# A change to a kernel

A Trainium2 kernel in raw Bass. Each change is traced through the code before it is run; then its result is given, and at the end why.

## The inputs

From the reference program:

~~~python
kernel_name = 'mk_gnn_resnorm_d4_gnn_r8_2c1adf'
~~~

The reference program's inputs, by name, type and shape:

~~~text
x: float32 [6250, 128]
src: int32 [106250]
dst: int32 [106250]
edge_attr_128: float32 [106250, 128]
edge_type_4: int32 [106250]
edge_weight: float32 [106250]
L0_gnn_u: float32 [64, 128]
L0_gnn_W1a: float32 [256, 256]
L0_gnn_b1a: float32 [256]
L0_gnn_W1b: float32 [256, 128]
L0_gnn_b1b: float32 [128]
L0_gnn_W2a: float32 [384, 256]
L0_gnn_b2a: float32 [256]
L0_gnn_W2b: float32 [256, 128]
L0_gnn_b2b: float32 [128]
L1_gnn_W: float32 [128, 128]
L1_gnn_b: float32 [128]
L1_gnn_Wr: float32 [128, 128]
L1_gnn_br: float32 [128]
L1_gnn_gamma: float32 [128]
L1_gnn_beta: float32 [128]
L2_gnn_W: float32 [128, 128]
L2_gnn_b: float32 [128]
L3_gnn_W1: float32 [4, 128, 128]
L3_gnn_root1: float32 [128, 128]
L3_gnn_b1: float32 [128]
L3_gnn_W2: float32 [4, 128, 128]
L3_gnn_root2: float32 [128, 128]
L3_gnn_b2: float32 [128]
~~~

## The kernel

This version passes the check below. Parts that the changes do not touch are left out, as marked.

~~~python
from contextlib import ExitStack
import numpy as np
import concourse.bass as bass
from concourse import mybir
P = 128
N = 6250
E = 106250
F = 128
HID = 256
RELS = 4
U = 4
GE = U * P
# ... lines 13 to 17 left out
BODY = 2 * SLOTS
# ... lines 19 to 25 left out
AW = 36
# ... lines 27 to 33 left out
CT = 5
CH = CT * P
CHUNKS = -(-N // (2 * CH)) * 2
NP = CHUNKS * CH
NT = NP // P
FRONT = NP - N
WINDOWS = -(-NP // WIN)
SUB = CH // 2
BT = 2
BLK = BT * P
# ... lines 44 to 46 left out
PAIR_WIN = 72
ACC = NP + PAIR_WIN
PRIME_BANK = 2
# ... lines 50 to 54 left out
LATE, LATE_HOTS, LATE_BANKS, LATE_LAG, NODE_LAG = 4, 4, 2, 2, 5
# ... lines 56 to 61 left out
RHI = NT // RANGES
CW = RELS * TW
PIECES = 3
D_UNITS = len(D_PAIRS) * 2 * RANGES
TAKES = D_UNITS * U + D_UNITS // RANGES
UNIT_AT = {PERIOD * (k // (2 * RANGES)) + k % (2 * RANGES): k for k in range(D_UNITS + 1)}
PRIME_PAIR = 4
# ... lines 69 to 75 stand in the diff
X_EVERY, X_FIRST, X_N = 25, 26, 4
X_PAIRS = range(X_FIRST, PAIRS, X_EVERY)
# ... lines 78 to 84 left out
A_BANKS = ((0, 13), (13, 26), (26, 38), (38, 50))
A_CODES, A_STAGES = 2, 2
A_PARTS = ((0, 9, 0), (9, 17, 1), (17, 25, 2), (25, 34, 0), (34, 42, 1), (42, 50, 2))
# ... lines 88 to 90 left out
UNITS = [[k for k in range(BLKS) if it * BODY + (HEAD if it else 0) < LIMIT[k] <= (it + 1) * BODY + HEAD] for it in range(WIDE)]
# ... lines 92 to 100 left out
def gnn(nc, x_rows, x_cols, src, dst, first, etype, eweight, ea_cols, W1a, b1a, b2b, biases, weights, out):
    with ExitStack() as ctx:
        def sb(name, shape, dt=F32):
            return ctx.enter_context(nc.sbuf_tensor(name, shape, dt))
        def sem(name):
            return ctx.enter_context(nc.semaphore(name))
        def sems(name, n):
            return [sem(f"{name}{i}") for i in range(n)]
        tables = [nc.dram_tensor("table_pre", [NP, HID], F32).ap(),
                  nc.dram_tensor("table_gcn", [NP, F], F32).ap(),
# ... lines 111 to 117 stand in the diff
        rest = acc[:, 1, 0:NP]
        X = sb("X", [P, NT, F])
# ... lines 120 to 129 left out
        ident = sb("ident", [P, P])
        iota = sb("iota", [P, P])
# ... lines 132 to 141 stand in the diff
        w_both = sb("w_both", [P, 2 * HID + weights.shape[1]])
        w1a = w_both[:, 0:2 * HID].rearrange("p (c n) -> p c n", c=2)
        w_all = w_both[:, 2 * HID:]
        def weight(at, parts, n):
            return w_all[:, at:at + parts * n].rearrange("p (c n) -> p c n", c=parts)
        w1b, w2a, w2b = weight(0, 2, F), weight(256, 3, HID), weight(1024, 2, F)
# ... lines 148 to 152 left out
        b1a_row = sb("b1a_row", [P, HID])
        b2b_row = sb("b2b_row", [P, F])
        c2 = sb("c2", [P, 2])
        stat = sb("stat", [P, 32])
        MINL, MAXL, SLOW, FAST, STEP, WOFF, EPSC, NMEAN, SSQ, VAR, RSTD, SCALE, SHIFT, WMIN, WMAX, WNEG, RNDS, STDB, WMAXP, WNEGP, UNTIL, DEV = range(22)
        roundsi = sb("roundsi", [1, 2], I32)
        hist = sb("hist", [P, NT])
        dsc = sb("dsc", [P, NT])
        dtmp = sb("dtmp", [P, NT])
        node_deg, node_some = sb("node_deg", [P, NP // P]), sb("node_some", [P, NP // P])
        bn = sb("bn", [P, 2, CT, 6])
# ... lines 164 to 172 left out
            sb(f"row_{x}", [P, NT]) for x in ("mean", "half", "var", "std", "rstd", "shift"))
        work = sb("work", [P, 12800])
        def view(at, *shape):
            size = int(np.prod(shape))
            names = "abc"[:len(shape)]
            return work[:, at:at + size].rearrange(
                f"p ({' '.join(names)}) -> p {' '.join(names)}", **dict(zip(names, shape)))
# ... lines 180 to 202 left out
        late_lo = sb("late_lo", [P, 2, U * PIECES, P], BF16)
# ... lines 204 to 209 left out
        kept = nc.dram_tensor("kept", [D_UNITS, P, U * RHI * CW], F32).ap()
# ... lines 211 to 256 left out
        b_w = view(4864, BLK)
        b_mean = view(5120, BLK)
        b_sum = view(5376, BT, F)
        b_rel = view(5632, BT, RELS * F)
        b_rels = [b_rel, view(6656, BT, RELS * F)]
        b_bn = view(6912, 2, CH)
        b1_xT, b1_u, b1_v, b1_w, b1_mean = (view(3840 + i * 2 * BLK, 2, BLK) for i in range(5))
# ... lines 264 to 276 stand in the diff
        A_BANKS_AT = (6, 7)
        D_BANKS = (6, 7)
        s_idx, s_idx2, s_param, s_weight = sem("s_idx"), sem("s_idx2"), sem("s_param"), sem("s_weight")
        s_const, s_ident, s_prep, s_vote, s_marks = sem("s_const"), sem("s_ident"), sem("s_prep"), sem("s_vote"), sem("s_marks")
        s_codes = sem("s_codes")
        s_acc, s_sources = sem("s_acc"), sem("s_sources")
        s_rounds = sem("s_rounds")
        gate = sem("gate")
# ... lines 285 to 289 left out
        slow_hot, slow_seg, slow_added = sem("slow_hot"), sem("slow_seg"), sem("slow_added")
        setup_step = sem("setup_step")
        pass_done, acc_zero, cleared = sem("pass_done"), sem("acc_zero"), sem("cleared")
        table_stored = [sems(f"table{p}_stored", (4, 2, 1, 2, 1)[p]) for p in range(5)]
        STORED = [None, (16 * CHUNKS // 2,) * 2, (16 * CHUNKS,), (16 * (BLKS - 2), 32), (16 * BLKS,)]
        ea_ready = sems("ea_ready", EAS)
        code_ready, a_filled, a_taken = sem("code_ready"), sem("a_filled"), sem("a_taken")
        a_stored, x_ready = sems("a_stored", A_STAGES), sems("x_ready", 2)
        wide_gathered = sems("wide_gathered", S)
        wide_hot, wide_seg, wide_added = sem("wide_hot"), sem("wide_seg"), sem("wide_added")
        late_gathered = sems("late_gathered", LATE)
        late_ones, late_ready, late_seg, late_added = sem("late_ones"), sem("late_ready"), sem("late_seg"), sem("late_added")
        a_ready, a_used = sems("a_ready", 3), sem("a_used")
# ... lines 303 to 312 stand in the diff
            for k in range(CHUNKS):
                body(k, k % 2, k == CHUNKS - 1)
        def blocks(eng, body):
            for k in range(BLKS):
                body(k, k == BLKS - 1)
        def bcols(k):
            return bass.ds(k * BLK, BLK)
        def X_rows(k):
            return X[:, bass.ds(k * BT, BT), :]
        def later(k, n):
            return not isinstance(k, int) or k >= n
        def quads(eng, body, between=None):
            for j in range(2):
                body(j, j + 2, 1)
            if between:
                between()
            with eng.Fori(0, STEPS) as it:
                for j in range(4):
                    body(it * 4 + (j + 2), j, it + (1 if j < 2 else 2))
        STEPS = (CHUNKS - 2) // 4
        USES = (STEPS, STEPS, STEPS + 1, STEPS + 1)
        def cols(k, sub=None):
            return bass.ds(k * CH, CH) if sub is None else bass.ds(k * CH + sub * SUB, SUB)
        def node_rows(table, k):
            return table.rearrange("(t p) c -> p t c", p=P)[:, bass.ds(k * CT, CT), :]
# ... lines 338 to 344 stand in the diff
            def load(k, slot, use):
                sp.wait_ge(y_done, k + 1)
                sp.sem_inc(gate, 1)
                sp.dma_start(xT0[:, slot, :], x_cols[:, cols(k)]).then_inc(xT0_ready[slot], 16)
            quads(sp, load)
        def start_act_loads(act):
# ... lines 351 to 355 left out
            act.dma_start(by_pair(staging_x), in_extra(dst[0:1, :]).rearrange("o d s -> (o d) s").partition_broadcast(P)
                          ).then_inc(s_idx, 16)
        def start_act_sources(act):
            act.dma_start(srci[:, :], src[:, 0:TILES]).then_inc(s_idx2, 16)
            act.dma_start(reli[:, 0:TILES], etype).then_inc(s_idx2, 16)
# ... lines 361 to 398 stand in the diff
            pool.memset(ones_b[:, :], 1.0).then_inc(s_const, 1)
            pool.memset(zeros_b[:, :], 0.0).then_inc(s_const, 1)
            pool.memset(stat[:, EPSC:EPSC + 1], EPS).then_inc(s_const, 1)
            pool.memset(basei[:, :], 0).then_inc(s_const, 1)
            for u in range(U):
                pool.memset(mid[:, u:u + 1], A_OFF[u] + A_WIDE[u] - 1 - A_MID).then_inc(s_const, 1)
            pool.iota(staging_d[:, P:P + GROUPS], pattern=[[1, GROUPS]], base=1, channel_multiplier=0).then_inc(s_const, 1)
            pool.iota(staging_d[:, 512:513], pattern=[[0, 1]], base=BLK, channel_multiplier=BLK).then_inc(s_const, 1)
            pool.iota(codef[:, :].bitcast(I32), pattern=[[1, TILES]], base=0, channel_multiplier=0).then_inc(s_const, 1)
# ... lines 408 to 430 stand in the diff
            done(dve, dve.tensor_copy(count[:, :], staging_d[:, P:P + GROUPS]))
            done(dve, dve.tensor_copy(bound[:, :], staging_d[:, 512:513]))
# ... lines 433 to 485 left out
        def start_dve_rounds(dve):
            dve.wait_ge(s_marks, 3)
            done(dve, dve.tensor_scalar(stat[:, SLOW:SLOW + 1], stat[:, SLOW:SLOW + 1], 0.0, None, ALU.is_gt))
            done(dve, dve.tensor_scalar(stat[:, FAST:FAST + 1], stat[:, SLOW:SLOW + 1], -1.0, 1.0, ALU.mult, ALU.add))
            done(dve, dve.tensor_scalar(stat[:, STEP:STEP + 1], stat[:, SLOW:SLOW + 1], float(WIN), None, ALU.mult))
            done(dve, dve.tensor_scalar(stat[:, RNDS:RNDS + 1], stat[:, SLOW:SLOW + 1], float(WINDOWS), 1.0, ALU.mult, ALU.add))
            done(dve, dve.tensor_copy(roundsi[:, 0:1], stat[0:1, RNDS:RNDS + 1]))
            dve.tensor_scalar(roundsi[:, 1:2], stat[0:1, RNDS:RNDS + 1], -1.0, None, ALU.add).then_inc(s_rounds, 1)
# ... lines 494 to 512 left out
        def fetch(pool, p, g, into, landed, skipped=0):
# ... lines 514 to 616 left out
        def load_bases(dve, it, slots=BASES):
# ... lines 618 to 642 left out
        def accumulate(dve, at, n, q, ago=0):
# ... lines 644 to 656 left out
        def slow0_dve(dve, r, it):
# ... lines 658 to 660 left out
            for q in range(BODY):
                if q == BASES:
                    at = at + load_bases(dve, it * BODY + BASES)
                slot = q % SLOTS0
# ... lines 665 to 671 left out
                there = acc[:, 0:3, bass.ds(at[q], WIN)]
                dve.wait_ge(slow0_seg, n + q + (1 + SLOTS0))
                dve.wait_ge(slow0_added, n + q + PRIME_BANK)
                dve.tensor_tensor(there, there, bank[4 + q % 2][:, 0:3 * WIN].rearrange("p (c w) -> p c w", c=3), ALU.add
                                  ).then_inc(slow0_added, 1)
# ... lines 677 to 686 stand in the diff
                for q in range(BODY):
                    if q == BASES:
                        at = at + load_bases(dve, n + BASES)
                    slot = q % SLOTS0
                    if (q - HOTS) % BODY in DENSE:
                        d = DENSE.index((q - HOTS) % BODY) - (0 if q >= HOTS else D)
                        dve.wait_ge(a_filled, it * D * 4 + (d + 1 + A_CODES) * 4)
                    one_hot(dve, n + q, n + q, q)
                    if it or q >= LAG:
                        accumulate(dve, at[q], n, q, LAG - q)
                    for h in range(2):
                        g = gat0[:, slot, 2 * h:2 * h + 2, :].rearrange("p u c -> p (u c)")
                        dve.wait_ge(gathered[slot], (it * 2 + (q // SLOTS0 + 1)) * 16 * U - padded(n + q) * 16)
                        dve.wait_ge(pre_done, (n + q) * 2 + h + 1 + 2 * EAS)
                        dve.tensor_tensor(g, g, bank[q % 2 * 2 + h][:, :], ALU.add).then_inc(pre_added, 1)
                    if q in DENSE:
                        codes(dve, n + q, it * D + DENSE.index(q), DENSE.index(q))
# ... lines 704 to 715 stand in the diff
            for q in range(LAG):
                accumulate(dve, at[q], GROUPS, q, LAG - q)
            dve.wait_ge(accumulated, GROUPS + PRIME_BANK)
            dve.sem_inc(pass_done, 1)
        LAST_AGGS = [AGG_AT[g] for g in AGG_AT if g >= GROUPS]
        FILLED_AT = {k: (g // BODY * D + sum(q < g % BODY for q in DENSE)) for g, k in AGG_AT.items()}
# ... lines 722 to 733 left out
        def pass0_pe(pe, before):
# ... lines 735 to 740 left out
            def pre(m, n, q, h, landed=ea_ready, summed=pre_added, done=pre_done, ring=EAS):
                slot = q % ring
# ... lines 743 to 750 left out
            def segment_sum(n, q, last=True):
# ... lines 752 to 755 left out
                into = bank[4 + q % 2]
# ... lines 757 to 770 left out
            def fill(d, q, b):
                j = DENSE.index(q)
                lo, hi = A_BANKS[b]
# ... lines 774 to 778 left out
                into = bank[A_BANKS_AT[b % 2]][:, 0:(hi - lo) * AW].rearrange("p (h w) -> p h w", w=AW)
# ... lines 780 to 793 left out
            def body(it):
                n = it * BODY
                for q in range(BODY):
                    dense = q - 1 in DENSE
                    more_pre = n + q + LAG < GROUPS
                    if dense:
                        fill(it * D, q - 1, 0)
                    if more_pre:
                        pre(it, n, q + LAG, 0)
                    if dense:
                        fill(it * D, q - 1, 1)
                    segment_sum(n + q, q)
                    if n + q in AGG_AT:
                        block_agg(pe, AGG_AT[n + q])
                    if dense:
                        fill(it * D, q - 1, 2)
                    if more_pre:
                        pre(it, n, q + LAG, 1)
                    if dense:
                        fill(it * D, q - 1, 3)
# ... lines 814 to 821 left out
            for it in range(ITERS0):
                body(it)
        def pass0_act(act, before):
            start_act_params(act)
            act.sem_inc(a_taken, 2)
            act.preload_act_table(ACT.Relu)
            act.wait_ge(s_param, PARAMS)
            act.wait_ge(s_ident, 1)
            act.activation(b1b_diag, ident[:, :], ACT.Copy, scale=bias[:, B1B:B1B + 1]).then_inc(n0_kept, 1)
            def take(it, q, b):
                j = DENSE.index(q)
                d = it * D + j
                lo, hi = A_BANKS[b]
# ... lines 835 to 839 left out
            def relu(n, q, summed, done):
# ... lines 841 to 844 left out
            with act.If(before > 0):
                with act.Fori(0, before) as r:
                    with act.Fori(0, ITERS0) as it:
                        for q in range(BODY):
                            relu((r * ITERS0 + it) * BODY, q, slow0_sum, slow0_relu)
                slow0_done(act, before)
            for it in range(ITERS0):
                for q in range(BODY):
                    if q - 2 in DENSE:
# ... lines 854 to 859 stand in the diff
                        take(it, q - 2, 2)
                        take(it, q - 2, 3)
        LAST_KEPT = [AGG_AT[g] for g in AGG_AT if g + 1 >= GROUPS]
        def keep_agg(act, k):
            act.wait_ge(n0_agg, k + 1)
            act.activation(acc[:, 1, bcols(k)], agg_of(k), ACT.Copy).then_inc(n0_kept, 1)
# ... lines 866 to 875 left out
        def degree_moves(sp, part):
            lo, hi, at = (0, FIRST_CHUNKS * CH, slice(0, FIRST_CHUNKS * CT)) if part == 0 else (
# ... lines 878 to 899 left out
        def pass0_sp(sp, before):
# ... lines 901 to 922 left out
            for g in range(GROUPS + A_LAG):
# ... lines 924 to 927 left out
                if g >= A_LAG and (g - A_LAG) % BODY in DENSE:
# ... lines 929 to 936 stand in the diff
            else:
# ... lines 938 to 1038 left out
        def wide_pe(pe, p, before, node):
# ... lines 1040 to 1055 left out
            def dense(step, i):
                lo, hi, slot = A_PARTS[i]
# ... lines 1058 to 1314 left out
        def unit_use(pe, p, k):
# ... lines 1316 to 1322 left out
            rows = X if p == 3 else h1
# ... lines 1324 to 1341 left out
        def norm_root(act, step, root, k, s, tiles):
            act.wait_ge(step, k * 4 + 2)
            act.activation(std[:, s, 0:tiles], mv[:, s, 0:tiles, 1], ACT.Sqrt, bias=stat[:, EPSC:EPSC + 1]).then_inc(root, 1)
# ... lines 1345 to 1351 left out
        def x_row(t):
            return X[:, bass.ds(t, 1), :].rearrange("p o f -> p (o f)")
        x3_high, x3_rest, x3_mid, x3_low = (sem(f"x3_{x}") for x in ("high", "rest", "mid", "low"))
# ... lines 1355 to 1357 left out
        def split_high(eng, k, of):
            for own, x in tile_runs(k):
                ins = eng.activation(x[:, :, 0, :], of[:, own, :], ACT.Copy)
            return ins
        def split_rest(eng, k, of, to):
            for own, x in tile_runs(k):
                ins = eng.tensor_tensor(to[:, own, :], of[:, own, :], x[:, :, 0, :], ALU.subtract)
            return ins
        def split_mid(eng, k, of):
            for own, x in tile_runs(k):
                ins = eng.activation(x[:, :, 1, :], of[:, own, :], ACT.Copy)
            return ins
        def split_low(eng, k, of):
            for own, x in tile_runs(k):
                ins = eng.tensor_tensor(x[:, :, 2, :], of[:, own, :], x[:, :, 1, :], ALU.subtract)
            return ins
        def node0_sp(sp):
            sp.wait_ge(pass_done, 1)
            for s in a_stored:
                sp.wait_ge(s, ITERS0 * (D // A_STAGES) * 16 + 16)
# ... lines 1378 to 1390 stand in the diff
            sp.sem_inc(gate, 1)
            sp.dma_start(mean_bias.rearrange("(p o) -> p o", o=1), bias[:, MB:MB + 1]).then_inc(s_mean, 16)
            sp.wait_ge(s_mean, 16)
            sp.sem_inc(gate, 1)
            sp.dma_start(mean_row[:, :], mean_bias.partition_broadcast(P)).then_inc(s_mean, 16)
        def a_load(sp, it, i):
            lo, hi, slot = A_PARTS[i]
# ... lines 1398 to 1419 left out
                    a_load(sp, it, i)
        def node0_pool(pool):
# ... lines 1422 to 1441 stand in the diff
            pe.wait_ge(s_ident, 1)
            pe.wait_ge(pass_done, 1)
            pe.wait_ge(a_taken, ITERS0 * D * 4 + 2)
            for c in range(2):
                mm = pe.matmul(bank[7][:, c:c + 1], w2a[:, 2, c * F:(c + 1) * F], bias[:, U0:U0 + 1], start=True, stop=True)
# ... lines 1447 to 1456 stand in the diff
                    for sub in range(2):
                        mm = pe.matmul(bank[hid_bank(k, c, sub)][:, 0:SUB], w2a[:, 1, c * F:(c + 1) * F],
# ... lines 1459 to 1465 stand in the diff
                pe.wait_ge(n0_relu, k * 4 + 4)
                if not last:
                    own_part(k + 1, 1)
                if later(k, 1):
# ... lines 1470 to 1483 stand in the diff
            chunks(pe, body)
        def hid_bank(k, c, sub):
            return sub + (4 if c else 2 if k % 2 == 0 else 0)
        def node0_act(act):
            def scaled(k, s):
                act.wait_ge(n0_step, k * 4 + 4)
                if later(k, 2):
                    act.wait_ge(table_stored[1][s], (k - s) * 8)
                act.sem_inc(gate, 1)
                for j in range(CT):
                    t = k * CT + j
                    ins = act.activation(rows[:, s, j, :], x_row(t), ACT.Copy, scale=dsc[:, bass.ds(t, 1)])
                ins.then_inc(n0_rows, 1)
            def high(k, s):
                act.wait_ge(n0_rows, k + 1)
                act.wait_ge(n0_aggT, min(k + 2, CHUNKS) * 2)
# ... lines 1500 to 1506 stand in the diff
                    for sub in range(2):
                        act.activation(h2T[:, s, c * CH + sub * SUB:c * CH + (sub + 1) * SUB],
                                       bank[hid_bank(k, c, sub)][:, 0:SUB], ACT.Relu, bias=c2[:, c:c + 1]).then_inc(n0_relu, 1)
                if later(k, 1):
                    norm_root(act, n0_step, n0_root, k - 1, 1 - s, CT)
                if k == 0:
                    by_row()
                if k == 2:
                    give_row()
                if k == 3:
# ... lines 1517 to 1532 stand in the diff
            take_row, by_row, give_row, spread = degree_moves(act, 1)
            take_row()
            act.preload_act_table(ACT.Sqrt)
            act.wait_ge(n0_dsc, 1)
            act.activation(dtmp[:, :], dsc[:, :], ACT.Sqrt).then_inc(n0_dsc, 1)
            act.wait_ge(n0_dsc, 3)
            chunks(act, body)
        def node0_dve(dve):
            def mean_of(k, s):
                dve.wait_ge(n0_kept, 1 + -(-(k + 1) * CH // BLK))
                dve.wait_ge(n0_spread, 16 * SPREADS + 16 * (k == FIRST_CHUNKS))
                if later(k, 2):
                    dve.wait_ge(n0_hid, 2 * (k - 1))
                for sub in range(2):
                    dve.tensor_tensor(aggT[:, s, sub * SUB:(sub + 1) * SUB], acc[:, 1, cols(k, sub)], acc[:, 2, cols(k, sub)],
                                      ALU.mult).then_inc(n0_aggT, 1)
            def applied(k, s):
# ... lines 1550 to 1560 stand in the diff
                if k == 1:
# ... lines 1562 to 1573 stand in the diff
                dve.wait_ge(n0_sum, k * 2 + 2)
# ... lines 1575 to 1608 stand in the diff
                    act.wait_ge(n1_res, k - 1)
                act.activation(b1_xT[:, k % 2, :], bank[0][:, 0:BLK], ACT.Copy).then_inc(n1_xT, 1)
                act.wait_ge(n1_res, k + 1)
                if k >= 2:
                    act.wait_ge(n1_y, k - 1)
                act.activation(b1_u[:, k % 2, :], bank[1][:, 0:BLK], ACT.Relu, bias=bias[:, GBR:GBR + 1]).then_inc(n1_u, 1)
# ... lines 1615 to 1617 left out
            for k in range(BLKS):
                if k + 2 < BLKS:
                    spread(k + 2)
                act.wait_ge(n1_mm, k + 1)
                if k >= 2:
                    act.wait_ge(n1_y, k - 1)
                act.activation(b1_v[:, k % 2, :], bank[2][:, 0:BLK], ACT.Relu, bias=bias[:, GB:GB + 1]).then_inc(n1_relu, 1)
                if k + 1 < BLKS:
                    residual(k + 1)
# ... lines 1627 to 1640 stand in the diff
        def node1_res(pe, k):
            if k >= BLKS:
                return
            pe.wait_ge(n1_xT, k + 1)
            if k:
                pe.wait_ge(n1_u, k)
            pe.matmul(bank[1][:, 0:BLK], w_res[:, :], b1_xT[:, k % 2, :], start=True, stop=True).then_inc(n1_res, 1)
        def node1_mm(pe, k):
            pe.wait_ge(n1_mean, k + 1)
            if k:
                pe.wait_ge(n1_relu, k)
            pe.matmul(bank[2][:, 0:BLK], w_gcn[:, :], b1_mean[:, k % 2, :], start=True, stop=True).then_inc(n1_mm, 1)
        def node1_mean(dve, k):
# ... lines 1654 to 1661 stand in the diff
            dve.wait_ge(n1_u, k + 1)
            dve.wait_ge(n1_relu, k + 1)
            dve.tensor_tensor(rest[:, bcols(k)], b1_u[:, k % 2, :], b1_v[:, k % 2, :], ALU.add).then_inc(n1_y, 1)
            dve.wait_ge(n1_y, k + 1)
            skip = 0 if k else FRONT
            dve.bn_stats(bn_y[:, k, :], rest[:, k * BLK + skip:(k + 1) * BLK]).then_inc(n1_bn, 1)
# ... lines 1668 to 1687 left out
        def batch_norm_dve(dve):
# ... lines 1689 to 1707 left out
            def body(k, s, last):
                dve.wait_ge(m_turn, k + 1)
                for t0, n, b in TILES_BACK[s]:
                    x = X[:, bass.ds(k * CT + t0, n), :]
                    dve.tensor_tensor(x, bank[b][:, 0:n * F].rearrange("p (t f) -> p t f", f=F), x, ALU.add).then_inc(m_sum, 1)
                if later(k, 1):
                    rows_stats(k - 1)
                if last:
                    rows_stats(k)
# ... lines 1717 to 1720 left out
            def done(ins):
                n[0] += 1
                ins.then_inc(m_step, 1)
                dve.wait_ge(m_step, n[0])
# ... lines 1725 to 1740 left out
            def low(k):
                dve.wait_ge(x3_mid, CHUNKS + k + 1)
                split_low(dve, k, split2[:, k % 2, :, :]).then_inc(x3_low, 1)
# ... lines 1744 to 1753 left out
        def batch_norm_act(act):
# ... lines 1755 to 1757 left out
            def body(k, s, last):
                if later(k, 2):
                    act.wait_ge(m_turn, k - 1)
                    act.sem_inc(gate, 1)
                act.activation(b_bn[:, s, :], rest[:, cols(k)], ACT.Identity, bias=stat[:, SHIFT:SHIFT + 1],
                               scale=stat[:, SCALE:SCALE + 1]).then_inc(m_u, 1)
# ... lines 1764 to 1767 left out
            def apply(k, s, last):
                for t in range(ON_DVE, CT):
                    t = k * CT + t
                    ins = act.activation(x_row(t), x_row(t), ACT.Identity, bias=row_shift[:, bass.ds(t, 1)],
                                         scale=row_rstd[:, bass.ds(t, 1)])
# ... lines 1773 to 1784 left out
        def batch_norm_pe(pe):
            def body(k, s, last):
                pe.wait_ge(m_u, k + 1)
                if later(k, 2):
                    pe.wait_ge(m_sum, k * 2 - 2)
                for t0, n, b in TILES_BACK[s]:
                    for j in range(n):
                        mm = pe.transpose(bank[b][:, j * P:(j + 1) * P], b_bn[:, s, (t0 + j) * P:(t0 + j + 1) * P], ident[:, :])
                mm.then_inc(m_turn, 1)
# ... lines 1794 to 1809 left out
        rel_xT, rel_root_mm, rel_mm, rel_emptied = (sem(f"rel_{x}") for x in ("xT", "root_mm", "mm", "emptied"))
# ... lines 1811 to 1871 left out
            sem(f"n2_{x}") for x in ("mm", "min", "exp", "u", "z", "sum", "step", "root", "turn2"))
# ... lines 1873 to 2164 left out
            late_pe(pe, 3, before, node3_pe_at)
            late_pe(pe, 4, before, node4_pe_at)
# ... lines 2167 to 2173 stand in the diff
            node0_dve(dve)
            wide_dve(dve, 1, before, node1_dve)
# ... lines 2176 to 2215 left out
~~~

## The check

Each version is built for the chip and then run in the instruction-level simulator with its race detector on. The run must end, and the outputs must be finite and agree with the reference within bounds. A version can fail by a data race, a semaphore race, a deadlock, NaN or inf, wrong values, a read of memory that it has not written, or a refusal by the build. The simulator fills memory that was never written with NaN and refuses most reads of bytes that still belong to an earlier tile.

## Change 1, to the kernel above

~~~diff
--- before.py
+++ after.py
@@ -69,7 +69,6 @@
 PADDED = TILES - -(-E // P)
 EARLY = 2
 FIRST_CHUNKS = CHUNKS - 1
-BIASED = 3
 SPREADS = 3
 INV_AT = LIMIT[-(-FIRST_CHUNKS * CH // BLK) - 1] + LAG + EAS + 3
 AGG_AT = {next(g for g in range(GROUPS + SLOTS) if g % SLOTS == SLOTS - 1 and g > LIMIT[k]): k for k in range(BLKS)}
@@ -111,7 +110,7 @@
                   nc.dram_tensor("table_mean", [NP, F], F32).ap(),
                   nc.dram_tensor("table_rel1", [NP * RELS, F], F32).ap(),
                   nc.dram_tensor("table_rel2", [NP * RELS, F], F32).ap()]
-        deg_row, inv_row = (nc.dram_tensor(x, [NP], F32).ap() for x in ("deg_row", "inv_row"))
+        deg_row, inv_row, rs_row = (nc.dram_tensor(x, [NP], F32).ap() for x in ("deg_row", "inv_row", "rs_row"))
         mean_bias = nc.dram_tensor("mean_bias", [F], F32).ap()
         adj = nc.dram_tensor("adj", [WIDE * D, P, NT * AW], FP16).ap()
         acc = sb("acc", [P, 3, ACC])
@@ -132,10 +131,8 @@
         iota_b = sb("iota_b", [P, P], BF16)
         ones_b = sb("ones_b", [P, P], BF16)
         zeros_b = sb("zeros_b", [P, P], BF16)
-        ones = sb("ones", [P, P])
         mid = sb("mid", [P, U])
         inv_nt = sb("inv_nt", [P, NT])
-        rs_nt = sb("rs_nt", [P, NT])
         mean_row = sb("mean_row", [P, F])
         b1b_diag = mean_row[:, :]
         more = sb("more", [P, 2 * SPLITS * F // 2])
@@ -264,13 +261,18 @@
         u_z, u_min = view(3840, UNIT, F), view(4608, UNIT, F)
         u_xT = view(5376, BLK)
         aggT = view(3840, 2, CH)
-        xT = view(5120, 2, CH)
+        xT = view(0, 4, CH)
+        low_rows = view(5120, 2, CT, F)
         h2T = view(6400, 2, 2 * CH)
         xT0 = view(5120, 4, CH)
         pre_rows = view(0, 4, CT, HID)
         xb = view(8960, 2, CH)
         tsum = view(10240, 2, CT, F)
         rows = view(11520, 2, CT, F)
+        parts = late_lo[:, 0, :, :].rearrange("p a c -> p (a c)")
+        b1a_parts, b1a_mid = parts[:, 0:HID], parts[:, HID:2 * HID]
+        pick, b2b_parts, b2b_mid = (parts[:, 2 * HID + i * P:2 * HID + (i + 1) * P] for i in range(3))
+        b1a_rest, b2b_rest = parts[:, 1024:1024 + 2 * HID].bitcast(F32), parts[:, 1024:1024 + 2 * P].bitcast(F32)
         staging_d = view(10240, TILES).bitcast(I32)
         staging_c = view(11072, GROUPS).bitcast(I32)
         bank = [ctx.enter_context(nc.psum_tensor(f"bank{i}", [P, 512], F32)) for i in range(8)]
@@ -303,10 +305,9 @@
         x_taken, x_used, x_summed = (sem(f"x_{x}") for x in ("taken", "used", "summed"))
         s_mean = sem("s_mean")
         pre_done, pre_added, relu_done = sem("pre_done"), sem("pre_added"), sem("relu_done")
-        (n0_agg, n0_kept, n0_aggT, n0_hid, n0_relu, n0_out, n0_step, n0_root, n0_rows, n0_c2, n0_dsc, n0_sum, n0_x) = (
-            sem(f"n0_{x}") for x in ("agg", "kept", "aggT", "hid", "relu", "out", "step", "root", "rows", "c2", "dsc", "sum", "x"))
+        (n0_agg, n0_kept, n0_aggT, n0_hid, n0_relu, n0_out, n0_step, n0_root, n0_rows, n0_c2, n0_dsc, n0_sum, n0_b2b) = (
+            sem(f"n0_{x}") for x in ("agg", "kept", "aggT", "hid", "relu", "out", "step", "root", "rows", "c2", "dsc", "sum", "b2b"))
         n0_inv, n0_row, n0_spread = (sem(f"n0_{x}") for x in ("inv", "row_moved", "spread"))
-        n0_xT = sems("n0_xT", 2)
         n0_inv_nt = sem("n0_inv_nt")
         block = ctx.enter_context(nc.Block())
         def chunks(eng, body):
@@ -338,7 +339,7 @@
         def block_rows(table, k):
             return table.rearrange("(t p) c -> p t c", p=P)[:, bass.ds(k * BT, BT), :]
         xT0_ready = sems("xT0_ready", 4)
-        y_done, y_added = sem("y_done"), sem("y_added")
+        y_done, y_copied = sem("y_done"), sem("y_copied")
         def start_sp(sp):
             sp.dma_start(w1a[:, :, :], W1a.rearrange("(c p) n -> p c n", p=P)).then_inc(s_weight, 16)
             sp.dma_start(b1a_row[:, :], b1a.partition_broadcast(P)).then_inc(s_weight, 16)
@@ -361,38 +362,55 @@
         def start_act_params(act):
             act.dma_start(bias[:, :], biases).then_inc(s_param, 16)
             act.dma_start(b2b_row[:, :], b2b.partition_broadcast(P)).then_inc(s_param, 16)
+        def start_act_weights(act):
             act.dma_start(w_all[:, :], weights).then_inc(s_param, 16)
         PARAMS = 16 * 3
         def start_pe(pe):
             pe.sem_inc(y_done, 4)
             pe.wait_ge(s_weight, 32)
+            pe.wait_ge(s_prep, B1A_DONE)
             def body(k, slot, use):
                 s = slot % 2
                 pe.wait_ge(xT0_ready[slot], use * 16)
-                pe.wait_ge(y_added, k * 3 + 3)
+                pe.wait_ge(y_copied, k * 3 + 3)
                 for t in range(CT):
-                    mm = pe.matmul(bank[3 * s + t // 2][:, t % 2 * HID:(t % 2 + 1) * HID], xT0[:, slot, t * P:(t + 1) * P],
-                                   w1a[:, 0, :], start=True, stop=True)
+                    into = bank[3 * s + t // 2][:, t % 2 * HID:(t % 2 + 1) * HID]
+                    pe.matmul(into, pick, b1a_parts, start=True, stop=False)
+                    mm = pe.matmul(into, xT0[:, slot, t * P:(t + 1) * P], w1a[:, 0, :], start=False, stop=True)
                 mm.then_inc(y_done, 1)
             quads(pe, body)
-        def start_dve_rows(dve):
+            pe.wait_ge(y_copied, CHUNKS * 3 + 6)
+        B1A_DONE = 10
+        PLACES_DONE = B1A_DONE + 8
+        def start_dve_bias(dve):
+            done(dve, dve.memset(pick, 0.0))
+            for i in range(3):
+                done(dve, dve.memset(pick[32 * i:32 * i + 1, :], 1.0))
             dve.wait_ge(s_weight, 32)
+            done(dve, dve.tensor_copy(b1a_parts, b1a_row[:, :]))
+            done(dve, dve.tensor_tensor(b1a_rest, b1a_row[:, :], b1a_parts, ALU.subtract))
+            done(dve, dve.tensor_copy(b1a_mid, b1a_rest))
+            done(dve, dve.tensor_tensor(b1a_rest, b1a_rest, b1a_mid, ALU.subtract))
+            done(dve, dve.tensor_copy(b1a_parts[32:64, :], b1a_mid[32:64, :]))
+            done(dve, dve.tensor_copy(b1a_parts[64:96, :], b1a_rest[64:96, :]))
+        def start_act_store(act):
             def body(k, slot, use):
                 s = slot % 2
-                dve.wait_ge(y_done, k + 5)
-                dve.wait_ge(table_stored[0][slot], use * 16)
+                act.wait_ge(y_done, k + 5)
+                act.wait_ge(table_stored[0][slot], use * 16)
                 for b in range(3):
                     n = 2 if b < 2 else 1
-                    dve.tensor_tensor(pre_rows[:, slot, 2 * b:2 * b + n, :],
-                                      bank[3 * s + b][:, 0:n * HID].rearrange("p (t h) -> p t h", t=n),
-                                      b1a_row[:, :].unsqueeze(1).broadcast_to([P, n, HID]), ALU.add).then_inc(y_added, 1)
-            quads(dve, body, lambda: start_dve_rounds(dve))
-        def start_act_store(act):
-            def body(k, slot, use):
-                act.wait_ge(y_added, k * 3 + 9)
+                    act.activation(pre_rows[:, slot, 2 * b:2 * b + n, :],
+                                   bank[3 * s + b][:, 0:n * HID].rearrange("p (t h) -> p t h", t=n), ACT.Copy).then_inc(y_copied, 1)
+                act.wait_ge(y_copied, k * 3 + 9)
                 act.dma_start(node_rows(tables[0], k), pre_rows[:, slot, :, :]).then_inc(table_stored[0][slot], 16)
             quads(act, body, lambda: start_act_sources(act))
+            act.wait_ge(s_const, CONSTANTS)
+            act.activation(acc[:, 2, 0:NP].rearrange("p (t c) -> p t c", c=P), zeros_b[:, :].unsqueeze(1).broadcast_to([P, NT, P]),
+                           ACT.Copy).then_inc(s_acc, 1)
+            act.activation(acc[:, 2, NP:ACC], zeros_b[:, 0:ACC - NP], ACT.Copy).then_inc(s_acc, 1)
         CONSTANTS = 9 + U
+        CLEARED = 4
         def start_pool(pool):
             pool.iota(staging_d[:, 0:P], pattern=[[1, P]], base=0, channel_multiplier=0).then_inc(s_const, 1)
             pool.memset(ident[:, :], 0.0).then_inc(s_const, 1)
@@ -408,23 +426,24 @@
             pool.wait_ge(s_const, 2)
             pool.affine_select(out=ident[:, :], in_=ident[:, :], compare_op=ALU.not_equal, fill=1.0, base=0,
                                pattern=[[-1, P]], channel_multiplier=1).then_inc(s_ident, 1)
+            pool.wait_ge(s_prep, PLACES_DONE)
+            pool.memset(acc[:, 0:2, :], 0.0).then_inc(s_acc, 1)
+            pool.memset(hist[:, :], 0.0).then_inc(s_acc, 1)
             pool.wait_ge(s_vote, 3)
             RMAX = bass.bass_isa.ReduceOp.max
             pool.partition_all_reduce(stat[:, SLOW:SLOW + 1], stat[:, MAXL:MAXL + 1], P, RMAX).then_inc(s_marks, 1)
             pool.partition_all_reduce(stat[:, WMAX:WMAX + 1], stat[:, WMAXP:WMAXP + 1], P, RMAX).then_inc(s_marks, 1)
             pool.partition_all_reduce(stat[:, WNEG:WNEG + 1], stat[:, WNEGP:WNEGP + 1], P, RMAX).then_inc(s_marks, 1)
-            pool.memset(acc[:, :, :], 0.0).then_inc(s_acc, 1)
-            pool.memset(hist[:, :], 0.0).then_inc(s_acc, 1)
-            pool.memset(ones[:, :], 1.0).then_inc(s_acc, 1)
         prepared = [0]
         def done(dve, ins):
             prepared[0] += 1
             ins.then_inc(s_prep, 1)
             dve.wait_ge(s_prep, prepared[0])
         def start_dve_votes(dve):
-            dve.sem_inc(y_added, 6)
+            dve.sem_inc(y_copied, 6)
             for stored in table_stored[0]:
                 dve.sem_inc(stored, 16)
+            start_dve_bias(dve)
             dve.wait_ge(s_const, CONSTANTS)
             done(dve, dve.tensor_copy(iota[:, :], staging_d[:, 0:P]))
             done(dve, dve.tensor_copy(iota_b[:, :], staging_d[:, 0:P]))
@@ -677,10 +696,10 @@
         def pass0_dve(dve, before):
             dve.sem_inc(accumulated, PRIME_BANK)
             dve.sem_inc(slow0_added, PRIME_BANK)
+            dve.sem_inc(slow_added, PRIME_BANK)
             dve.memset(stat[:, WOFF:WOFF + 1], 0.0).then_inc(setup_step, 1)
             dve.sem_inc(pre_added, PRIME_PAIR)
             dve.sem_inc(slow0_sum, PRIME_PAIR)
-            dve.wait_ge(s_acc, 2)
             def body(it):
                 n = it * BODY
                 at = load_bases(dve, n)
@@ -704,12 +723,14 @@
                     if n + q == INV_AT - 2:
                         inverse(dve, 0)
             with dve.If(before > 0):
+                dve.wait_ge(s_acc, CLEARED)
                 with dve.Fori(0, before) as r:
                     round_setup(dve, 0, r, 0, before + 1)
                     with dve.Fori(0, ITERS0) as it:
                         slow0_dve(dve, r, it)
                 slow0_done(dve, before)
             round_setup(dve, 0, before, LAG, before + 1)
+            dve.wait_ge(s_acc, CLEARED)
             for it in range(ITERS0):
                 body(it)
             at = load_bases(dve, GROUPS)
@@ -854,6 +875,8 @@
                         take(it, q - 2, 0)
                         take(it, q - 2, 1)
                     relu(it * BODY, q, pre_added, relu_done)
+                    if it * BODY + q == 2:
+                        start_act_weights(act)
                     if it * BODY + q - 1 in AGG_AT:
                         keep_agg(act, AGG_AT[it * BODY + q - 1])
                     if q - 2 in DENSE:
@@ -929,8 +952,6 @@
                     store((g - A_LAG) // BODY * D + DENSE.index((g - A_LAG) % BODY))
         A_LAG = 7
         def slow_dve(dve, p, before):
-            if p == 1:
-                dve.sem_inc(slow_added, PRIME_BANK)
             dve.memset(stat[:, WOFF:WOFF + 1], 0.0).then_inc(setup_step, 1)
             if p == 1:
                 dve.wait_ge(acc_zero, 1)
@@ -1378,13 +1399,13 @@
             sp.sem_inc(gate, 1)
             x_tiles = x_rows.rearrange("(t p) f -> p t f", p=P)
             def load(k, s, last):
-                if later(k, 2):
-                    sp.wait_ge(n0_hid, 2 * (k - 1))
+                if later(k, 4):
+                    sp.wait_ge(n0_hid, 2 * (k - 3))
                 sp.sem_inc(gate, 1)
-                sp.dma_start(xT[:, s, :], x_cols[:, cols(k)]).then_inc(n0_xT[s], 16)
+                sp.dma_start(xT[:, k % 4, :], x_cols[:, cols(k)]).then_inc(xT0_ready[k % 4], 16)
                 if k == 0:
                     sp.dma_start(X[:, 0:2 * CT, :], x_tiles[:, 0:2 * CT, :]).then_inc(x_ready[0], 16)
-                if k == 1:
+                if k == 3:
                     sp.dma_start(X[:, 2 * CT:, :], x_tiles[:, 2 * CT:, :]).then_inc(x_ready[1], 16)
             chunks(sp, load)
             sp.wait_ge(s_param, PARAMS)
@@ -1422,20 +1443,10 @@
             pool.wait_ge(n0_agg, BLKS)
             pool.sem_inc(gate, 1)
             pool.memset(acc[:, 0, :], 0.0).then_inc(acc_zero, 1)
-            def biased(k):
-                if k in (0, 2):
-                    pool.wait_ge(x_ready[k // 2], 16)
-                    pool.sem_inc(gate, 1)
-                x = X[:, bass.ds(k * CT, CT), :]
-                pool.tensor_tensor(x, x, b2b_row[:, :].unsqueeze(1).broadcast_to([P, CT, F]), ALU.add).then_inc(n0_x, 1)
-            for k in range(BIASED):
-                biased(k)
             def store(k, s, last):
                 pool.wait_ge(n0_rows, k + 1)
                 pool.sem_inc(gate, 1)
                 pool.dma_start(node_rows(tables[1], k), rows[:, s, :, :]).then_inc(table_stored[1][s], 16)
-                if k + BIASED < CHUNKS:
-                    biased(k + BIASED)
             chunks(pool, store)
         def node0_pe(pe):
             pe.wait_ge(s_param, PARAMS)
@@ -1447,10 +1458,12 @@
             mm.then_inc(n0_c2, 1)
             for k in LAST_AGGS:
                 block_agg(pe, k)
+            def x_cols_loaded(k):
+                return (USES[k % 4] + k // 4 + 1) * 16
             def own_part(k, c):
                 for sub in range(2):
                     pe.matmul(bank[hid_bank(k, c, sub)][:, 0:SUB], w2a[:, 0, c * F:(c + 1) * F],
-                              xT[:, k % 2, sub * SUB:(sub + 1) * SUB], start=True, stop=False)
+                              xT[:, k % 4, sub * SUB:(sub + 1) * SUB], start=True, stop=False)
             def body(k, s, last):
                 pe.wait_ge(n0_aggT, k * 2 + 2)
                 for c in range(2):
@@ -1459,7 +1472,7 @@
                                        aggT[:, s, sub * SUB:(sub + 1) * SUB], start=False, stop=True)
                     mm.then_inc(n0_hid, 1)
                 if not last:
-                    pe.wait_ge(n0_xT[1 - s], ((k + 1) // 2 + 1) * 16)
+                    pe.wait_ge(xT0_ready[(k + 1) % 4], x_cols_loaded(k + 1))
                     if k:
                         pe.wait_ge(n0_relu, k * 4 - 2)
                     own_part(k + 1, 0)
@@ -1470,14 +1483,16 @@
                     pe.wait_ge(n0_sum, k * 2)
                 else:
                     pe.wait_ge(n0_dsc, 1)
+                    pe.wait_ge(n0_b2b, 6)
                 for t0, n, b in TILES_IN:
                     for j in range(n):
+                        pe.matmul(bank[b][:, j * F:(j + 1) * F], pick, b2b_parts, start=True, stop=False)
                         for c in range(2):
                             at = c * CH + (t0 + j) * P
                             mm = pe.matmul(bank[b][:, j * F:(j + 1) * F], h2T[:, s, at:at + P], w2b[:, c, :],
-                                           start=(c == 0), stop=(c == 1))
+                                           start=False, stop=(c == 1))
                 mm.then_inc(n0_out, 1)
-            pe.wait_ge(n0_xT[0], 16)
+            pe.wait_ge(xT0_ready[0], x_cols_loaded(0))
             own_part(0, 0)
             pe.wait_ge(n0_kept, 1 + BLKS)
             own_part(0, 1)
@@ -1500,7 +1515,7 @@
                 split_high(act, k, rows[:, s, :, :]).then_inc(x3_high, 1)
             def mid_of(k, s):
                 act.wait_ge(x3_rest, k + 1)
-                split_mid(act, k, tsum[:, s, :, :]).then_inc(x3_mid, 1)
+                split_mid(act, k, low_rows[:, s, :, :]).then_inc(x3_mid, 1)
             def body(k, s, last):
                 for c in range(2):
                     act.wait_ge(n0_hid, 2 * k + c + 1)
@@ -1517,16 +1532,19 @@
                     spread(0)
                     act.dma_start(inv_nt[:, :], inv_row.rearrange("(t p) -> p t", p=P), allow_slow_non_contiguous=True
                                   ).then_inc(n0_inv_nt, 16)
+                if later(k, 3):
+                    mid_of(k - 3, 1 - s)
                 if later(k, 2):
+                    scaled(k - 2, s)
+                    high(k - 2, s)
+                if last:
+                    scaled(k - 1, 1 - s)
+                    norm_root(act, n0_step, n0_root, k, s, CT)
+                    high(k - 1, 1 - s)
+                    scaled(k, s)
                     mid_of(k - 2, s)
-                if later(k, 1):
-                    scaled(k - 1, 1 - s)
-                    high(k - 1, 1 - s)
-                if last:
-                    norm_root(act, n0_step, n0_root, k, s, CT)
-                    scaled(k, s)
+                    high(k, s)
                     mid_of(k - 1, 1 - s)
-                    high(k, s)
                     mid_of(k, s)
             for k in LAST_KEPT:
                 keep_agg(act, k)
@@ -1550,11 +1568,12 @@
                 norm_apply(dve, n0_step, n0_root, k, s, CT, lambda j: tsum[:, s, j, :], lambda j: x_row(k * CT + j))
             def rest(k, s):
                 dve.wait_ge(x3_high, k + 1)
-                dve.wait_ge(x3_low, k)
-                split_rest(dve, k, rows[:, s, :, :], tsum[:, s, :, :]).then_inc(x3_rest, 1)
+                if k >= 2:
+                    dve.wait_ge(x3_low, k - 1)
+                split_rest(dve, k, rows[:, s, :, :], low_rows[:, s, :, :]).then_inc(x3_rest, 1)
             def low(k):
                 dve.wait_ge(x3_mid, k + 1)
-                split_low(dve, k, tsum[:, k % 2, :, :]).then_inc(x3_low, 1)
+                split_low(dve, k, low_rows[:, k % 2, :, :]).then_inc(x3_low, 1)
             def body(k, s, last):
                 if not last:
                     mean_of(k + 1, 1 - s)
@@ -1562,12 +1581,9 @@
                     inverse(dve, 1)
                 if later(k, 1):
                     applied(k - 1, 1 - s)
-                if later(k, 2):
-                    low(k - 2)
                 dve.wait_ge(n0_out, k + 1)
-                dve.wait_ge(n0_x, k + 1)
-                if later(k, 2):
-                    dve.wait_ge(x3_low, k - 1)
+                if k in (0, 2):
+                    dve.wait_ge(x_ready[k // 2], 16)
                 for t0, n, b in TILES_IN:
                     dve.tensor_tensor(tsum[:, s, t0:t0 + n, :], bank[b][:, 0:n * F].rearrange("p (t f) -> p t f", f=F),
                                       X[:, bass.ds(k * CT + t0, n), :], ALU.add).then_inc(n0_sum, 1)
@@ -1575,34 +1591,52 @@
                 norm_stats(dve, n0_step, k, s, CT, lambda j: tsum[:, s, j, :])
                 if last:
                     applied(k, s)
-                if later(k, 1):
+                if later(k, 3):
+                    low(k - 3)
+                if later(k, 2):
+                    rest(k - 2, s)
+                if last:
+                    low(k - 2)
                     rest(k - 1, 1 - s)
-                if last:
                     low(k - 1)
                     rest(k, s)
                     low(k)
             mean_of(0, 0)
+            dve.wait_ge(s_param, PARAMS)
+            dve.tensor_copy(b2b_parts, b2b_row[:, :]).then_inc(n0_b2b, 1)
+            dve.wait_ge(n0_b2b, 1)
+            dve.tensor_tensor(b2b_rest, b2b_row[:, :], b2b_parts, ALU.subtract).then_inc(n0_b2b, 1)
+            dve.wait_ge(n0_b2b, 2)
+            dve.tensor_copy(b2b_mid, b2b_rest).then_inc(n0_b2b, 1)
+            dve.wait_ge(n0_b2b, 3)
+            dve.tensor_tensor(b2b_rest, b2b_rest, b2b_mid, ALU.subtract).then_inc(n0_b2b, 1)
+            dve.tensor_copy(b2b_parts[32:64, :], b2b_mid[32:64, :]).then_inc(n0_b2b, 1)
+            dve.wait_ge(n0_b2b, 5)
+            dve.tensor_copy(b2b_parts[64:96, :], b2b_rest[64:96, :]).then_inc(n0_b2b, 1)
             dve.wait_ge(n0_c2, 1)
             dve.tensor_tensor(c2[:, :], bank[7][:, 0:2], bias[:, B2A0:B2A1 + 1], ALU.add)
             dve.tensor_scalar(dsc[:, :], hist[:, :], 1.0, None, ALU.max).then_inc(n0_dsc, 1)
             dve.wait_ge(n0_dsc, 2)
             dve.reciprocal(dsc[:, :], dtmp[:, :]).then_inc(n0_dsc, 1)
             chunks(dve, body)
-        (n1_turn, n1_xT, n1_res, n1_rs, n1_mean, n1_mm, n1_relu, n1_y, n1_bn, n1_one, n1_bc, n1_root, n1_u) = (
-            sem(f"n1_{x}") for x in ("turn", "xT", "res", "rs", "mean", "mm", "relu", "y", "bn", "one", "bc", "root", "u"))
+        (n1_turn, n1_xT, n1_res, n1_mean, n1_mm, n1_relu, n1_y, n1_bn, n1_one, n1_root, n1_u) = (
+            sem(f"n1_{x}") for x in ("turn", "xT", "res", "mean", "mm", "relu", "y", "bn", "one", "root", "u"))
+        n1_rs = sems("n1_rs", 2)
         def node1_act(act):
             act.wait_ge(n0_step, CHUNKS * 4)
             act.wait_ge(n0_inv_nt, 16)
+            act.wait_ge(x3_low, CHUNKS)
             act.preload_act_table(ACT.Sqrt)
-            act.activation(rs_nt[:, :], inv_nt[:, :], ACT.Sqrt).then_inc(n1_root, 1)
+            act.activation(dtmp[:, :], node_deg[:, :], ACT.Sqrt).then_inc(n1_root, 1)
             act.wait_ge(n1_root, 1)
+            for lo, hi in ((0, FIRST_CHUNKS), (FIRST_CHUNKS, CHUNKS)):
+                act.dma_start(rs_row[lo * CH:hi * CH].rearrange("(p t) -> p t", p=P), dtmp[:, lo * CT:hi * CT]).then_inc(n0_row, 16)
+            act.wait_ge(n0_row, 128)
             def spread(k):
                 if k >= 2:
-                    act.wait_ge(n1_bc, k - 1)
-                for j in range(BT):
-                    ins = act.activation(b1_w[:, k % 2, j * P:(j + 1) * P], ident[:, :], ACT.Copy,
-                                         scale=rs_nt[:, k * BT + j:k * BT + j + 1])
-                ins.then_inc(n1_rs, 1)
+                    act.wait_ge(n1_mean, k - 1)
+                    act.sem_inc(gate, 1)
+                act.dma_start(b1_w[:, k % 2, :], rs_row[k * BLK:(k + 1) * BLK].partition_broadcast(P)).then_inc(n1_rs[k % 2], 16)
             def residual(k):
                 act.wait_ge(n1_turn, k + 1)
                 if k >= 2:
@@ -1627,14 +1661,10 @@
         def node1_turn(pe, k):
             if k >= BLKS:
                 return
-            pe.wait_ge(n1_rs, k + 1)
             if k:
-                pe.wait_ge(n1_mean, k)
                 pe.wait_ge(n1_xT, k)
             else:
-                pe.wait_ge(s_acc, 3)
                 pe.wait_ge(n0_step, CHUNKS * 4)
-            pe.matmul(bank[3][:, 0:BLK], ones[:, :], b1_w[:, k % 2, :], start=True, stop=True).then_inc(n1_bc, 1)
             for j in range(BT):
                 mm = pe.transpose(bank[0][:, j * P:(j + 1) * P], X[:, k * BT + j, :], ident[:, :])
             mm.then_inc(n1_turn, 1)
@@ -1654,8 +1684,8 @@
             block_added(dve, 1, k)
             if k >= 2:
                 dve.wait_ge(n1_mm, k - 1)
-            dve.wait_ge(n1_bc, k + 1)
-            dve.tensor_tensor(b1_mean[:, k % 2, :], acc[:, 0, bcols(k)], bank[3][:, 0:BLK], ALU.mult).then_inc(n1_mean, 1)
+            dve.wait_ge(n1_rs[k % 2], (k // 2 + 1) * 16)
+            dve.tensor_tensor(b1_mean[:, k % 2, :], acc[:, 0, bcols(k)], b1_w[:, k % 2, :], ALU.mult).then_inc(n1_mean, 1)
         def node1_y(dve, k):
             dve.wait_ge(n1_mean, k + 1)
             clear(dve, k)
@@ -2167,7 +2197,7 @@
         @block.vector
         def _(dve):
             start_dve_votes(dve)
-            start_dve_rows(dve)
+            start_dve_rounds(dve)
             start_dve_edges(dve)
             before = load_rounds(dve)
             pass0_dve(dve, before)
~~~

### Trace

1. Hunks in order.
- Constants: `BIASED` goes.
- DRAM: `rs_row` is added.
- SBUF: `ones` and `rs_nt` go.
- Views: `xT` moves to work 0..2560 with four slots. `low_rows` takes 5120..6400. `parts` aliases `late_lo[:, 0]` and holds `pick` and the bf16 bias pieces.
- Semaphores: `n0_x` becomes `n0_b2b`, `n0_xT` goes, `y_added` becomes `y_copied`. `n1_rs` becomes a pair; `n1_bc` goes.
- `start_act_params` loses the `w_all` load to a new `start_act_weights`.
- `start_pe` adds a bias matmul. `start_act_store` copies PSUM and clears `acc[:, 2]`. Pool clears `acc[:, 0:2]` earlier.
- `pass0_dve`: `s_acc` waits become `CLEARED`, and `slow_added` is primed here.
- `pass0_act`: calls `start_act_weights(act)` when `it * BODY + q == 2`.
- node0: x loads go four deep on `xT0_ready`; b2b enters through PE; the split stages run one chunk later.
- node1: the broadcast of the root goes through `rs_row` and DMA.

2. Bias matmul in the start phase. `s_prep` counts one memset, three row memsets and six split steps, so 10 = `B1A_DONE`. `pick` is all zero but rows 0, 32 and 64, and `b1a_parts` holds high, mid and low pieces in those quadrants. All 128 rows are written by the first copy, so no NaN meets a zero. Both operands are bf16. Do two groups in one bank disturb each other? The PSUM page of the Trainium skill says `first_mm` clears bits over the bank, not data. Group t=0 is complete before t=1 starts, so the sums stand.

3. Sizes. `late_lo[:, 0]` has 12*128 = 1536 bf16 columns, and `parts[:, 1024:1536]` as fp32 is 256 columns. It fits.

4. `y_copied`. DVE primes 6. PE k=0 needs 3, k=1 needs 6, k=2 needs 9, which is chunk 0's three ACT copies. CHUNKS = 10, so the last wait 36 equals 6+30. ACT k=0 waits `y_done` 5, that is the prime 4 plus PE's chunk 0. Banks 0-2 and 3-5 alternate correctly.

5. `s_acc`. Pool gives 2 and ACT gives 2, which is `CLEARED` = 4. Both DVE paths wait for it. Whether staging data lies in `acc` stands in lines left out.

6. The parameter loads. After the change `start_act_params` issues two DMAs, into `bias` and `b2b_row`, each `.then_inc(s_param, 16)`, for 32. The third is now in `def start_act_weights(act): act.dma_start(w_all[:, :], weights).then_inc(s_param, 16)`. `PARAMS = 16 * 3` is unchanged at 48. Who waits for 48, and where does that stand relative to the new call?

7. `pass0_act` reads in order: `start_act_params(act)`, `act.sem_inc(a_taken, 2)`, `act.preload_act_table(ACT.Relu)`, `act.wait_ge(s_param, PARAMS)`, `act.wait_ge(s_ident, 1)`, then the `b1b_diag` activation. Only after those, inside `for it in range(ITERS0)` at q=2 of the first body, stands `start_act_weights(act)`. No hunk touches the wait. The hunk offsets (+19 at 704, +21 at 854, with two lines added between) leave no room for an unseen edit there.

8. Value at that wait: 16 + 16 = 32, needed 48. The missing 16 comes from a DMA that the same ACT stream issues later. Can ACT pass the wait another way? `start_act_weights` is a new name, so unprinted old lines cannot call it, and the only call in the diff is the one after the wait. Could another old instruction raise `s_param`? The three printed loads make exactly 48, matching the constant, so nothing printed supplies more. ACT stops here for good.

9. What follows from the stop. ACT gives no `relu` output, so PE and DVE in pass 0 run out of work: `segment_sum` lacks its inputs, `accumulated` does not reach `GROUPS + PRIME_BANK`, `pass_done` is not raised, and node0 never starts. The start phase on ACT precedes this and completes, so this is the first stop.

10. The remaining places, briefly. x loads in node0: `USES` = (2, 2, 3, 3), so chunk 0 waits (2+0+1)*16 = 48 on slot 0 and chunk 4 waits 64. Load 4 waits `n0_hid` 2, which means chunk 0 is read out. That is right.

11. Split stages, last trip k=9. ACT issues `scaled(8)`, `norm_root`, `high(8)`, `scaled(9)` and only then `mid_of(7)`. `scaled(9)` writes `rows[:, 1]`, which holds chunk 7. Its waits are `n0_step` 40 and `table_stored[1][1]` 64. DVE issues `applied(9)`, which raises `n0_step` to 40, before `low(6)` and `rest(7)`, and `rest(7)` reads `rows[:, 1]`. The wait on `x3_rest` 8 is in `mid_of(7)`, after the write. Nothing orders the two, so that is a data race as well. In a middle trip, k=5, `mid_of(2)` waits `x3_rest` 3 before `scaled(3)` overwrites chunk 1, which is safe.

12. `n0_b2b` counts six increments, and PE waits for 6. `n0_row` and the `rs_row` moves rest partly on lines left out (`degree_moves`), so the 128 is not judged.

13. Weighing. Two faults stand. The unordered write to `rows` in node0's last chunk lies behind pass 0, which cannot end. The wait for `s_param` 48 with 32 available, its last 16 issued behind it on the same queue, holds on every schedule and is met first. The forecast is a hang.

Verdict before the run: it deadlocks (chance of passing: 3 in 100).

### Result

The version deadlocked.

~~~text
DeadlockException: Deadlock detected!
simulate(): machine quiescent with 5 timeline(s) still parked — deadlock:
  Core 0: ACT waits for an instruction of its own.
  The program has branches, so an instruction said to be still to come may never run.
  Core 0: ACT is stuck at I-29789 (EventSemaphore, just before kernel.py:851): s_param (Sem102) is 32 and must be >= 48. ACT I-30028 (DMACopy, kernel.py:366) would add 16, but comes 88 instructions after this wait, on the same engine.
  Core 0: PE is stuck at I-37478 (EventSemaphore, just before kernel.py:780): relu_done (Sem188) is 0 and must be >= 2. ACT I-30012 (Activation, kernel.py:865) would add 1, but comes 79 instructions after I-29789, where ACT is stuck; 415 more instructions would add to it.
  Core 0: PL is stuck at I-6458 (EventSemaphore, just before kernel.py:535): seg_done (Sem123) is 8 and must be >= 9. PE I-37494 (Matmult, kernel.py:789) would add 1, but comes 16 instructions after I-37478, where PE is stuck; 207 more instructions would add to it.
  Core 0: SP is stuck at I-406 (EventSemaphore, just before kernel.py:929): pre_done (Sem186) is 13 and must be >= 14. PE I-37497 (Matmult, kernel.py:769) would add 1, but comes 18 instructions after I-37478, where PE is stuck; 410 more instructions would add to it.
  Core 0: DVE is stuck at I-60977 (EventSemaphore, just before kernel.py:666): seg_done (Sem123) is 8 and must be >= 9. PE I-37494 (Matmult, kernel.py:789) would add 1, but comes 16 instructions after I-37478, where PE is stuck; 207 more instructions would add to it.
~~~

## Trying a fix

Steps 6 to 8 found it: `s_param` is 32 against 48 because `pass0_act` waits before `start_act_weights`, ACT I-30028, 88 instructions behind. That wait needs only `bias`, hence 32. Step 11's unordered write of `rows` by `scaled(9)` is mended too, waiting first in `mid_of(7)`.

~~~diff
--- before.py
+++ after.py
@@ -826,4 +826,5 @@
                     segment_sum(n + q, q)
                     if n + q in AGG_AT:
+                        pe.wait_ge(s_param, PARAMS)
                         block_agg(pe, AGG_AT[n + q])
                     if dense:
@@ -847,5 +848,5 @@
             act.sem_inc(a_taken, 2)
             act.preload_act_table(ACT.Relu)
-            act.wait_ge(s_param, PARAMS)
+            act.wait_ge(s_param, PARAMS - 16)
             act.wait_ge(s_ident, 1)
             act.activation(b1b_diag, ident[:, :], ACT.Copy, scale=bias[:, B1B:B1B + 1]).then_inc(n0_kept, 1)
@@ -1542,6 +1543,6 @@
                     norm_root(act, n0_step, n0_root, k, s, CT)
                     high(k - 1, 1 - s)
+                    mid_of(k - 2, s)
                     scaled(k, s)
-                    mid_of(k - 2, s)
                     high(k, s)
                     mid_of(k - 1, 1 - s)
~~~

ACT passes at 32 and later issues the third load. PE then waits for 48 before `block_agg`, which likely reads those weights; ACT can reach the load by then, so no cycle arises. `mid_of(7)` needs `x3_rest` 8, which follows `norm_root(9)` and `high(7)`, both already issued. The early clear of `acc` looks sound, while the `n0_row` total of 128 and the meaning of `node_deg` rest on unseen lines. A pass is likely. Chance of passing: 77 in 100.

The patched version passed the check.

The pass confirms that ACT gets by at 32 and that the third load arrives for the later waits for `PARAMS`; the patched version was not run on a chip. The lowered count in `pass0_act`, the second edit in the diff, cures the stop. The wait before `block_agg` rests on a guess at left-out lines and may be extra order. No run tested it or the move of `mid_of` alone, and that move gives up issuing `scaled(9)` ahead of `mid_of(7)`.

## Why change 1 failed

A wait cannot be met by an increment issued behind it in its own stream; that comes from the code and the message. Before the change all three loads were issued ahead of the wait. The lowered count still covers `bias`: only two loads are issued by then.

A chip would hang too, since the sequencer takes each engine's instructions in order and nothing else printed raises `s_param`.

The trace in hindsight. Steps 6 to 8 decided it, and the result shows their 32 against 48. Step 9's chain is borne out: PE is stuck on `relu_done`.

Steps 5 and 12 left `acc` staging and `n0_row` open on left-out lines. The failing run stopped before node0; the patched version ran through both and passed.

Step 11's second fault was never reached in the failing version, so no run shows it. The printed waits leave `scaled(9)` and `rest(7)` unordered there. In the patched version `mid_of(7)` waits for `x3_rest` ahead of `scaled(9)`, which orders the read before the write.

To carry over. When a DMA is moved later in an engine's stream, find every wait on its semaphore, and check that none that counts its increment must be passed, on that engine or on one it waits for, before the stream can reach the new place.
